# A change to a kernel

A Trainium2 kernel in Tile. Each change is traced through the code before it is run; then its result is given, and at the end why.

## The inputs

From the reference program:

~~~python
kernel_name = 'mk_sandwich_d2_jaxref_r8_966fe1'
~~~

The reference program's inputs, by name, type and shape:

~~~text
L0_attn_hidden_states: float32 [2, 512, 512]
L0_attn_W_in: float32 [2048, 512]
L0_attn_conv_w: float32 [1024, 4]
L0_attn_conv_b: float32 [1024]
L0_attn_W_x: float32 [64, 1024]
L0_attn_W_dt: float32 [1024, 32]
L0_attn_b_dt: float32 [1024]
L0_attn_A_log: float32 [1024, 16]
L0_attn_D: float32 [1024]
L0_attn_W_out: float32 [512, 1024]
L0_ffn_gate_qweight: int32 [64, 1376]
L0_ffn_gate_scales: float16 [4, 1376]
L0_ffn_gate_zeros: int32 [4, 172]
L0_ffn_up_qweight: int32 [64, 1376]
L0_ffn_up_scales: float16 [4, 1376]
L0_ffn_up_zeros: int32 [4, 172]
L0_ffn_down_qweight: int32 [172, 512]
L0_ffn_down_scales: float16 [11, 512]
L0_ffn_down_zeros: int32 [11, 64]
L1_attn_Wq: float32 [512, 16, 32]
L1_attn_bq: float32 [16, 32]
L1_attn_Wk: float32 [512, 16, 1]
L1_attn_bk: float32 [16, 1]
L1_attn_Wv: float32 [512, 16, 1]
L1_attn_bv: float32 [16, 1]
L1_ffn_gate_w: float32 [512, 8]
L1_ffn_up_w: float32 [512, 1024]
L1_ffn_down_w: float32 [1024, 512]
L1_ffn_fc1_w: float32 [512, 256]
L1_ffn_fc2_w: float32 [256, 512]
L1_ffn_expert_w: float32 [256, 256]
L1_ffn_ln_gamma: float32 [512]
L1_ffn_ln_beta: float32 [512]
~~~

## The kernel

This version passes the check below.

~~~python
from contextlib import ExitStack
import concourse.bass as bass
import concourse.tile as tile
from concourse import mybir
from concourse.bass import ts
from concourse.masks import make_identity
from concourse._compat import with_exitstack
F32 = mybir.dt.float32
F32R = mybir.dt.float32r
F16 = mybir.dt.float16
I32 = mybir.dt.int32
AF = mybir.ActivationFunctionType
ALU = mybir.AluOpType
AX = mybir.AxisListType
PSUM = bass.MemoryType.PSUM
DRAM = bass.MemoryType.DRAM
P = 128
B = 2
S = 512
H = 512
KH = H // P
TU = 256
TT = TU // P
NU = B * S // TU
UB = S // TU
TB = S // P
HIST = 4
NW = HIST + TU
D_IN = 1024
NCH = D_IN // P
N_ST = 16
R_DT = 32
N_SSM = R_DT + 2 * N_ST
KCONV = 4
NQ = NCH // 2
NG = 4
TG = P // NG
NGR = N_ST // NG
NRUN = TU // TG
K_DT = 3 * R_DT + 2
INTER = 1376
PACK = 8
IC = [min(P, INTER - i * P) for i in range((INTER + P - 1) // P)]
NP = (len(IC) + 1) // 2
SPLIT = 6
HD = 16
NH = 32
INT, LAT, NE = 1024, 256, 8
N2 = 30
WS = 1024
def side_by_side(*runs):
    live = [[g, n, 0] for g, n in runs]
    while live:
        r = min(live, key=lambda r: r[2] / r[1])
        try:
            next(r[0])
            r[2] += 1
        except StopIteration:
            live.remove(r)
@with_exitstack
def tile_sandwich(
    ctx, tc, x_in, W_inT, chan, W_xT, W_dtT, b_dt, W_outT,
    gate_q, gate_s, gate_z, up_q, up_s, up_z, down_q, down_s, down_z,
    Wq, bq, Wk, bk, Wv, bv,
    gate_w, up_w, down_w, fc1_w, fc2_w, expert_wT, ln_gamma, ln_beta, out,
):
    nc = tc.nc
    def pool(scope, name, bufs=1, space=None):
        kw = {"space": space} if space is not None else {"reuse_waits": "tile"}
        return scope.enter_context(tc.tile_pool(name=name, bufs=bufs, **kw))
    def f32(ap):
        return ap.bitcast(F32)
    const = pool(ctx, "const")
    xpool = pool(ctx, "xres")
    stat = pool(ctx, "stat", 2)
    tmp = pool(ctx, "tmp", 7)
    seq = pool(ctx, "seq")
    dram = pool(ctx, "dram", 1, DRAM)
    ps_da = pool(ctx, "psda", 1, PSUM)
    ps_ht = pool(ctx, "psht", 2, PSUM)
    ps_y = pool(ctx, "psy", 1, PSUM)
    ps_mm = pool(ctx, "psmm", 3, PSUM)
    def t2k(name, dt=F32):
        return tmp.tile([P, 512], dt, tag="t2k", name=name)
    def mm(name):
        return ps_mm.tile([P, 512], F32, tag="mm", name=name)
    def mm3(ps, ops):
        n = len(ops)
        for i, (lh, ll, rh, rl) in enumerate(ops):
            nc.tensor.matmul(ps, lh, rh, start=(i == 0), stop=False)
            nc.tensor.matmul(ps, lh, rl, start=False, stop=False)
            nc.tensor.matmul(ps, ll, rh, start=False, stop=(i == n - 1))
    ident = const.tile([P, P], F32, name="ident")
    make_identity(nc, ident)
    mhalf = const.tile([P, 8], F32, name="mhalf")
    nc.gpsimd.memset(mhalf, -0.5)
    phalf = const.tile([P, TB], F32, name="phalf")
    nc.gpsimd.memset(phalf, 0.5)
    place = const.tile([P, TG], F32, name="place")
    nc.vector.tensor_reduce(place, ident.rearrange("p (t n) -> p t n", n=NG), AX.X, ALU.add)
    x = []
    for t in range(B * S // P):
        xt = xpool.tile([P, H], F32, tag=f"x{t}", name=f"x{t}")
        nc.sync.dma_start(out=xt, in_=x_in[ts(t, P), :])
        x.append(xt)
    NCP = KCONV + 2 + N_ST
    ch = const.tile([P, NCH, NCP], F32, name="ch")
    nc.gpsimd.dma_start(out=ch, in_=chan)
    wx = const.tile([P, NCH, N_SSM], F32, name="wx")
    nc.gpsimd.dma_start(out=wx, in_=W_xT.rearrange("(c p) r -> p c r", p=P))
    def moments(srcs, name):
        mv = stat.tile([P, len(srcs), 2], F32, tag=f"mv{len(srcs)}", name=f"mv_{name}", bufs=6)
        for i, s in enumerate(srcs):
            st = stat.tile([P, 6], F32, tag="st", name=f"st_{name}_{i}", bufs=6)
            nc.vector.bn_stats(st, s)
            nc.vector.bn_aggr(mv[:, i, :], st)
        return mv
    def scale_shift(mv, name):
        n = mv.shape[1]
        rs = stat.tile([P, n], F32, tag=f"rs{n}", name=f"rs_{name}", bufs=6)
        nc.vector.tensor_scalar(rs, mv[:, :, 1], 1e-5, None, ALU.add)
        nc.gpsimd.tensor_tensor(rs, rs, mhalf[:, :n], ALU.pow)
        nm = stat.tile([P, n], F32, tag=f"nm{n}", name=f"nm_{name}", bufs=6)
        nc.vector.scalar_tensor_tensor(nm, mv[:, :, 0], -1.0, rs, ALU.mult, ALU.mult)
        return rs, nm
    def normed_T(xs, xh, xl, c0, name):
        for g in range(0, len(xs), 2):
            rs, nm = scale_shift(moments(xs[g : g + 2], f"{name}_{g}"), f"{name}_{g}")
            for j in range(2):
                i = g + j
                xn = t2k(f"xn_{name}_{i}")
                nc.scalar.activation(
                    xn, xs[i], AF.Identity, bias=nm[:, j : j + 1], scale=rs[:, j : j + 1]
                )
                tp = mm(f"tp_{name}_{i}")
                for kc in range(KH):
                    nc.tensor.transpose(tp[:, ts(kc, P)], xn[:, ts(kc, P)], ident)
                tv = tp.rearrange("p (k t) -> p k t", k=KH)
                cols = slice(c0 + i * P, c0 + (i + 1) * P)
                nc.scalar.copy(xh[:, :, cols], tv)
                nc.vector.tensor_sub(xl[:, :, cols], tv, f32(xh[:, :, cols]))
    def add_normed(xt, src, rs, nm, i, name):
        ln = t2k(f"ln_{name}_{i}")
        nc.scalar.activation(ln, src, AF.Identity, bias=nm[:, i : i + 1], scale=rs[:, i : i + 1])
        nc.gpsimd.tensor_add(xt, xt, ln)
    A = const.tile([P, NCH, N_ST], F32, name="A")
    nc.scalar.activation(A, ch[:, :, KCONV + 2 :], AF.Exp)
    nc.vector.tensor_scalar(A, A, -1.0, None, ALU.mult)
    diagD = const.tile([P, NCH, P], F32, name="diagD")
    hD = const.tile([P, NCH], F32, name="hD")
    nc.vector.tensor_scalar(hD, ch[:, :, KCONV + 1], 0.5, None, ALU.mult)
    for c in range(NCH):
        nc.scalar.activation(diagD[:, c, :], ident, AF.Copy, scale=hD[:, c : c + 1])
    wdt = const.tile([K_DT, D_IN], F32R, name="wdt")
    part = const.tile([P, 2], F32, name="part")
    nc.gpsimd.memset(part[:, 0:1], 1.0)
    nc.gpsimd.memset(part[64:, 0:1], 0.0)
    nc.gpsimd.memset(part[96:97, 0:1], 1.0)
    nc.vector.tensor_scalar(part[:, 1:2], part[:, 0:1], -1.0, 1.0, ALU.mult, ALU.add)
    def prep_dt():
        for i in range(2):
            cs = ts(i, 512)
            wf = t2k(f"wdtf{i}")
            for r in range(3):
                nc.sync.dma_start(out=wf[r * R_DT : (r + 1) * R_DT, :], in_=W_dtT[:, cs])
            for r in range(2):
                nc.sync.dma_start(out=wf[96 + r : 97 + r, :], in_=b_dt[cs].unsqueeze(0))
            w_ = wf[:K_DT, :]
            hi = t2k(f"wdth{i}", F32R)[:K_DT, :]
            nc.vector.tensor_copy(hi, w_)
            nc.vector.tensor_sub(w_, w_, f32(hi))
            nc.vector.tensor_scalar(w_, w_, part[:K_DT, 1:2], None, ALU.mult)
            nc.vector.scalar_tensor_tensor(
                wdt[:, cs], f32(hi), part[:K_DT, 0:1], w_, ALU.mult, ALU.add
            )
    das = []
    for i in range(2):
        da = ps_da.tile([P, 2, TU], F32, tag=f"da{i}", name=f"da{i}")
        nc.vector.memset(da[:, :, 0:1], 0.0)
        das.append(da)
    da_i = [0]
    u_dram, g_dram, z_dram = {}, {}, {}
    hist, xT, u0 = {}, {}, []
    def p0x(k, w, wip):
        first = k * TU % S == 0
        xh = wip.tile([P, KH, NW], F32R, tag="pxh", name=f"pxh{k}")
        xl = wip.tile([P, KH, NW], F32R, tag="pxl", name=f"pxl{k}")
        xT[k] = (xh, xl)
        normed_T(x[k * TT : (k + 1) * TT], xh, xl, HIST, f"m{k}")
        if first:
            for t_ in (xh, xl):
                nc.gpsimd.memset(f32(t_[:, :, 0:HIST]), 0.0)
        else:
            for t_, h_ in zip((xh, xl), hist[k - 1]):
                nc.gpsimd.tensor_copy(t_[:, :, 0:HIST], f32(h_))
        if (k + 1) * TU % S:
            hist[k] = []
            for t_, nm in ((xh, "h"), (xl, "l")):
                h_ = wip.tile([P, KH, HIST], F32R, tag=f"hist{nm}", name=f"hist{nm}{k}")
                nc.gpsimd.tensor_copy(h_, f32(t_[:, :, TU : TU + HIST]))
                hist[k].append(h_)
        yield
        u_dram[k] = []
        for j in range(NQ):
            cv = t2k(f"cv{k}_{j}")
            for i in range(2):
                c = 2 * j + i
                ps = mm(f"px{k}_{c}")
                wh, wl = w["x"][j]
                mm3(
                    ps[:, :NW],
                    [
                        (wh[:, q, ts(i, P)], wl[:, q, ts(i, P)], xh[:, q, :], xl[:, q, :])
                        for q in range(KH)
                    ],
                )
                o = cv[:, ts(i, TU)]
                nc.scalar.activation(
                    o, ps[:, 1 : 1 + TU], AF.Identity,
                    bias=ch[:, c, KCONV : KCONV + 1], scale=ch[:, c, 0:1],
                )
                for q in range(1, KCONV):
                    nc.vector.scalar_tensor_tensor(
                        o, ps[:, 1 + q : 1 + q + TU], ch[:, c, q : q + 1], o, ALU.mult, ALU.add
                    )
                yield
            th = t2k(f"cth{k}_{j}")
            nc.scalar.activation(th, cv, AF.Tanh, scale=0.5)
            u = seq.tile([P, 512], F32, tag="u", name=f"u{k}_{j}", bufs=4)
            nc.vector.scalar_tensor_tensor(u, th, 1.0, cv, ALU.add, ALU.mult)
            ud = dram.tile([P, 512], F32, tag=f"ud{k}_{j}", name=f"ud{k}_{j}")
            nc.sync.dma_start(out=ud, in_=u)
            u_dram[k].append(ud)
            if k == 0:
                u0.append(u)
            yield
    def p0g(k, w):
        xh, xl = xT[k]
        g_dram[k] = []
        for h in range(2):
            gd = dram.tile([P, TT, 512], F32, tag=f"gd{k}_{h}", name=f"gd{k}_{h}")
            for i in range(TT):
                ps = mm(f"pg{k}_{i}_{h}")
                wh, wl = w["g"][h]
                cols = slice(HIST + i * P, HIST + (i + 1) * P)
                mm3(
                    ps,
                    [(xh[:, q, cols], xl[:, q, cols], wh[:, q, :], wl[:, q, :]) for q in range(KH)],
                )
                th = t2k(f"gth{k}_{i}_{h}")
                nc.scalar.activation(th, ps, AF.Tanh, scale=0.5)
                nc.vector.scalar_tensor_tensor(th, th, 1.0, ps, ALU.add, ALU.mult)
                nc.sync.dma_start(out=gd[:, i, :], in_=th)
                yield
            g_dram[k].append(gd)
    cx = {}
    def load_u(k, q, name):
        u = seq.tile([P, 512], F32, tag="u", name=f"{name}{k}_{q}", bufs=4)
        nc.sync.dma_start(out=u, in_=u_dram[k][q])
        return u
    def p0b(k):
        us = u0 if k == 0 else [load_u(k, q, "ub") for q in range(NQ)]
        uv = [u.rearrange("p (c t) -> p c t", c=2) for u in us]
        ps = mm(f"psm{k}")
        for i in range(TT):
            for c in range(NCH):
                nc.tensor.matmul(
                    ps[:, ts(i, N_SSM)], uv[c // 2][:, c % 2, ts(i, P)], wx[:, c, :],
                    start=(c == 0), stop=(c == NCH - 1),
                )
        sm = stat.tile([P, TT, N_SSM], F32, tag="sm", name=f"sm{k}")
        nc.scalar.activation(
            sm, ps[:, : TT * N_SSM].rearrange("p (i r) -> p i r", i=TT), AF.Copy, scale=0.5
        )
        sq = stat.tile([P, TT, N_SSM], F32, tag="sq", name=f"sq{k}", bufs=1)
        nc.gpsimd.tensor_mul(sq, sm, sm)
        ss = stat.tile([P, 3, TT], F32, tag="ss", name=f"ss{k}")
        parts = [(0, R_DT), (R_DT, R_DT + N_ST), (R_DT + N_ST, N_SSM)]
        for j, (lo, hi) in enumerate(parts):
            nc.vector.tensor_reduce(ss[:, j, :], sq[:, :, lo:hi], AX.X, ALU.add)
            nc.vector.tensor_scalar(ss[:, j, :], ss[:, j, :], 1.0 / (hi - lo), 1e-6, ALU.mult, ALU.add)
        sf = ss.rearrange("p j i -> p (j i)")
        nc.gpsimd.tensor_tensor(sf, sf, mhalf[:, : 3 * TT], ALU.pow)
        for j, (lo, hi) in enumerate(parts):
            nc.gpsimd.tensor_mul(
                sm[:, :, lo:hi], sm[:, :, lo:hi],
                ss[:, j, :].unsqueeze(2).to_broadcast([P, TT, hi - lo]),
            )
        yield
        bd = dram.tile([2 * NGR, TU, NG], F32, tag=f"bd{k}", name=f"bd{k}")
        for i in range(TT):
            nc.sync.dma_start(
                out=bd[:, ts(i, P), :].rearrange("g t n -> t g n"),
                in_=sm[:, i, R_DT:].rearrange("p (g n) -> p g n", n=NG),
            )
        cr = stat.tile([NGR * NRUN, P], F32, tag="cr", name=f"cr{k}", bufs=1)
        nc.sync.dma_start(
            out=cr, in_=bd[NGR:].rearrange("g (j t) n -> (g j) (t n)", t=TG)
        )
        tc_ = mm(f"cT{k}")
        nc.tensor.transpose(tc_[:, : NGR * NRUN], cr, ident[: NGR * NRUN, : NGR * NRUN])
        cp = stat.tile([P, NGR, NRUN], F32, tag="cp", name=f"cp{k}")
        nc.scalar.copy(cp, tc_[:, : NGR * NRUN].rearrange("p (g j) -> p g j", g=NGR))
        ts3 = stat.tile([P, TT, K_DT], F32R, tag="ts3", name=f"ts3_{k}", bufs=1)
        nc.gpsimd.memset(f32(ts3[:, :, 96:K_DT]), 1.0)
        nc.vector.tensor_copy(ts3[:, :, 0:R_DT], sm[:, :, 0:R_DT])
        nc.vector.tensor_sub(ts3[:, :, R_DT : 2 * R_DT], sm[:, :, 0:R_DT], f32(ts3[:, :, 0:R_DT]))
        nc.vector.tensor_copy(ts3[:, :, 2 * R_DT : 3 * R_DT], f32(ts3[:, :, 0:R_DT]))
        tt_ = mm(f"tsT{k}")
        for i in range(TT):
            nc.tensor.transpose(tt_[:K_DT, ts(i, P)], f32(ts3[:, i, :]), ident)
        tsT = stat.tile([K_DT, TU], F32R, tag="tsT", name=f"tsT{k}")
        nc.scalar.copy(tsT, tt_[:K_DT, :TU])
        cx[k] = {"dt": [], "du": [], "cp": cp, "bd": bd, "tsT": tsT}
        yield
    def p0dt(k, q):
        u = u0[q] if k == 0 else load_u(k, q, "ud")
        ps = mm(f"pv{k}_{q}")
        for i in range(2):
            nc.tensor.matmul(
                ps[:, ts(i, TU)], wdt[:, ts(2 * q + i, P)], cx[k]["tsT"], start=True, stop=True
            )
        e = t2k(f"e{k}_{q}")
        nc.scalar.activation(e, ps, AF.Abs)
        nc.scalar.activation(e, e, AF.Exp, scale=-1.0)
        lg = t2k(f"lg{k}_{q}")
        nc.scalar.activation(lg, e, AF.Ln, bias=1.0)
        dt = seq.tile([P, 2, TU], F32, tag="dt", name=f"dt{k}_{q}", bufs=4)
        df = dt.rearrange("p c t -> p (c t)")
        nc.vector.scalar_tensor_tensor(df, ps, 0.0, lg, ALU.max, ALU.add)
        nc.vector.tensor_scalar(lg, e, 1.0, 1.0, ALU.add, ALU.subtract)
        nc.gpsimd.tensor_sub(e, e, lg)
        nc.gpsimd.tensor_add(df, df, e)
        du = seq.tile([P, 2, TU], F32, tag="du", name=f"du{k}_{q}", bufs=4)
        nc.vector.scalar_tensor_tensor(
            du.rearrange("p c t -> p (c t)"), u, 0.5, df, ALU.mult, ALU.mult
        )
        cx[k]["dt"].append(dt)
        cx[k]["du"].append(du)
    carry = {}
    def scan(k):
        s = cx[k]
        first = k * TU % S == 0
        last = (k + 1) * TU % S == 0
        z_dram[k] = []
        if not last:
            carry[k] = seq.tile([P, NCH, N_ST], F32, tag="carry", name=f"carry{k}")
        if not first:
            ek = seq.tile([P, NCH, N_ST], F32, tag="ek", name=f"ek{k}")
        brs, csts = [], []
        for g in range(NGR):
            br = seq.tile([P, TU, NG], F32, tag="br", name=f"br{k}_{g}", bufs=4)
            nc.sync.dma_start(out=br, in_=s["bd"][g].partition_broadcast(P))
            brs.append(br)
            cst = seq.tile([P, NRUN, TG], F32, tag="cst", name=f"cst{k}_{g}", bufs=5)
            sh = [P, NRUN, TG]
            nc.gpsimd.tensor_mul(
                cst, place.unsqueeze(1).to_broadcast(sh), s["cp"][:, g, :].unsqueeze(2).to_broadcast(sh)
            )
            csts.append(cst)
        for q in range(NQ):
            dt, du = s["dt"][q], s["du"][q]
            cs = slice(2 * q, 2 * q + 2)
            u = load_u(k, q, "uy")
            y = ps_y.tile([P, TT, 2 * P], F32, tag="y", name=f"y{k}_{q}")
            for i in range(TT):
                for c in range(2):
                    nc.tensor.matmul(
                        y[:, i, ts(c, P)], u[:, c * TU + i * P : c * TU + (i + 1) * P],
                        diagD[:, 2 * q + c, :], start=(i == 0 and c == 0), stop=False,
                        skip_group_check=True,
                    )
            if not first:
                eq = ek[:, cs, :]
                nc.gpsimd.tensor_mul(eq, A[:, cs, :], dt[:, :, 0:1].to_broadcast([P, 2, N_ST]))
                nc.scalar.activation(eq, eq, AF.Exp)
                nc.gpsimd.tensor_mul(eq, eq, carry[k - 1][:, cs, :])
            for g in range(NGR):
                ns = slice(g * NG, (g + 1) * NG)
                bx = seq.tile([P, 2, TU, NG], F32, tag="bx", name=f"bx{k}_{q}_{g}", bufs=2)
                for c in range(2):
                    nc.gpsimd.tensor_mul(
                        bx[:, c], du[:, c, :].unsqueeze(2).to_broadcast([P, TU, NG]), brs[g]
                    )
                if not first:
                    nc.gpsimd.tensor_add(bx[:, :, 0, :], bx[:, :, 0, :], ek[:, cs, ns])
                for n in range(NG):
                    da = das[da_i[0] % 2]
                    da_i[0] += 1
                    for c in range(2):
                        nc.scalar.activation(
                            da[:, c, 1:], dt[:, c, 1:], AF.Exp,
                            scale=A[:, 2 * q + c, g * NG + n : g * NG + n + 1],
                        )
                    flat = bx[:, :, :, n].rearrange("p c t -> p (c t)")
                    nc.vector.tensor_tensor_scan(
                        flat, da.rearrange("p c t -> p (c t)"), flat, 0.0, ALU.mult, ALU.add
                    )
                yield
                if not last:
                    nc.gpsimd.tensor_copy(carry[k][:, cs, ns], bx[:, :, TU - 1, :])
                for i in range(TT):
                    hxs = []
                    for j in range(2):
                        ht = ps_ht.tile([P, 2, 2 * P], F32, tag="ht", name=f"ht{k}_{q}_{g}_{i}_{j}")
                        for r in range(2):
                            t0 = i * P + (2 * j + r) * TG
                            for c in range(2):
                                nc.tensor.transpose(
                                    ht[:, r, ts(c, P)],
                                    bx[:, c, t0 : t0 + TG, :].rearrange("p t n -> p (t n)"), ident,
                                )
                        hx = seq.tile([P, 2, 2 * P], F32, tag="hx", name=f"hx{k}_{q}_{g}_{i}_{j}", bufs=2)
                        nc.scalar.copy(hx, ht)
                        hxs.append(hx)
                    for j in range(2):
                        for r in range(2):
                            b = 2 * j + r
                            nc.tensor.matmul(
                                y[b * TG : (b + 1) * TG, i, :], csts[g][:, i * (P // TG) + b, :],
                                hxs[j][:, r, :], start=False,
                                stop=(g == NGR - 1 and i == TT - 1),
                                skip_group_check=True,
                            )
                yield
            gt = t2k(f"g{k}_{q}")
            gv = gt.rearrange("p (i d) -> p i d", i=TT)
            nc.sync.dma_start(out=gv, in_=g_dram[k][q // 2][:, :, ts(q % 2, 2 * P)])
            nc.vector.tensor_mul(gv, gv, y)
            zd = dram.tile([P, 512], F32, tag=f"zd{k}_{q}", name=f"zd{k}_{q}")
            nc.sync.dma_start(out=zd, in_=gt)
            z_dram[k].append(zd)
            if k + 1 < NU:
                p0dt(k + 1, q)
            yield
    chunks = {}
    def split_to_dram(key, i, src, st, eng):
        if i == 0:
            chunks[key] = [
                dram.tile([P, WS], F32, tag=f"{nm}_{key}", name=f"{nm}_{key}") for nm in "hl"
            ]
        hi = st.tile([P, 512], F32R, tag="phi", name=f"phi_{key}_{i}", bufs=2)
        nc.scalar.copy(hi, src)
        eng.tensor_sub(src, src, f32(hi))
        for d, t_ in zip(chunks[key], (f32(hi), src)):
            nc.sync.dma_start(out=d[:, ts(i, 512)], in_=t_)
    def prep(st):
        def plain(key, part):
            for i in range(2):
                w = st.tile([P, 512], F32, tag="pw", name=f"pw_{key}_{i}")
                src, k = part(i)
                nc.sync.dma_start(out=w.rearrange("p (k n) -> p k n", k=k), in_=src)
                split_to_dram(key, i, w, st, nc.gpsimd)
                yield
        def rows(key, W, k0):
            return plain(key, lambda i: (
                W[(k0 + i) * P : (k0 + i + 1) * P, :].rearrange("(k p) n -> p k n", p=P), 1,
            ))
        def cols(key, W, c0):
            return plain(key, lambda i: (
                W[i * 2 * P : (i + 1) * 2 * P, c0 : c0 + 256].rearrange("(k p) n -> p k n", p=P), 2,
            ))
        for j in range(4):
            yield from rows(f"wo{j}", W_outT, 2 * j)
        shift = st.tile([P, 1], I32, tag="shift", name="shift", bufs=1)
        nc.gpsimd.iota(shift, pattern=[[0, 1]], base=0, channel_multiplier=4)
        nc.vector.tensor_scalar(shift, shift, 28, None, ALU.bitwise_and)
        zd = {}
        for nm, zr in (("g", gate_z), ("u", up_z), ("d", down_z)):
            ng, nz = zr.shape
            r = ng * nz // 8
            zi = st.tile([r, 8], I32, tag="zi", name=f"zi_{nm}")
            nc.sync.dma_start(
                out=zi, in_=zr.rearrange("g n -> (g n)").rearrange("(r w) -> r w", w=8)
            )
            zu = st.tile([r, 8, PACK], I32, tag="zu", name=f"zu_{nm}")
            for j in range(PACK):
                nc.vector.tensor_scalar(
                    zu[:, :, j], zi, 4 * j, 15, ALU.logical_shift_right, ALU.bitwise_and
                )
            zf = st.tile([r, 8, PACK], F16, tag="zf", name=f"zf_{nm}")
            nc.vector.tensor_scalar(zf, zu, 1.0, None, ALU.add)
            z = dram.tile([ng, nz * PACK], F16, tag=f"z_{nm}", name=f"z_{nm}")
            nc.sync.dma_start(
                out=z.rearrange("g n -> (g n)").rearrange("(r w) -> r w", r=r),
                in_=zf.rearrange("r w e -> r (w e)"),
            )
            zd[nm] = z
            yield
        def gptq(key, qw, sc, z, g0, ng, c0, w):
            cs = slice(c0, c0 + w)
            n = WS // ng
            hg = ng // 2
            total = qw.shape[0] * PACK
            for i in range(2):
                q = st.tile([P, hg, n], I32, tag="pw", name=f"q_{key}_{i}")
                s = st.tile([P, hg, n], F16, tag="s", name=f"s_{key}_{i}", bufs=2)
                zz = st.tile([P, hg, n], F16, tag="z", name=f"z_{key}_{i}", bufs=2)
                wf = f32(q)
                gs = [g0 + i * hg + g for g in range(hg)]
                rows = [max(0, min(P, total - g * P)) for g in gs]
                if w < n or min(rows) < P:
                    nc.gpsimd.memset(q, 0)
                    nc.gpsimd.memset(s, 0.0)
                    nc.gpsimd.memset(zz, 0.0)
                for g, r in zip(range(hg), rows):
                    if r:
                        r0 = gs[g] * P // PACK
                        nc.sync.dma_start(
                            out=q[:r, g, :w],
                            in_=qw[r0 : r0 + r // PACK, cs].unsqueeze(1).to_broadcast([r // PACK, PACK, w]),
                        )
                if rows[0]:
                    g1 = gs[0] + sum(r > 0 for r in rows)
                    nc.sync.dma_start(out=s[:, :, :w], in_=sc[gs[0] : g1, cs].partition_broadcast(P))
                    nc.sync.dma_start(out=zz[:, :, :w], in_=z[gs[0] : g1, cs].partition_broadcast(P))
                nc.vector.tensor_scalar(
                    q, q, shift, 15, ALU.logical_shift_right, ALU.bitwise_and
                )
                nc.vector.tensor_tensor(wf, q, zz, ALU.subtract)
                nc.vector.tensor_mul(wf, wf, s)
                split_to_dram(key, i, wf.rearrange("p g n -> p (g n)"), st, nc.vector)
                yield
        for j in range(NP):
            w = sum(IC[2 * j : 2 * j + 2])
            yield from gptq(f"fg{j}", gate_q, gate_s, zd["g"], 0, KH, 256 * j, w)
            yield from gptq(f"fu{j}", up_q, up_s, zd["u"], 0, KH, 256 * j, w)
        for j in range(NP):
            yield from gptq(f"fd{j}", down_q, down_s, zd["d"], 2 * j, 2, 0, H)
        for j in range(4):
            yield from cols(f"lu{j}", up_w, 256 * j)
        yield from cols("f1", fc1_w, 0)
        wex = t2k("wex").rearrange("p (k m) -> p k m", k=LAT // P)
        nc.sync.dma_start(out=wex, in_=expert_wT.rearrange("(k p) m -> p k m", p=P))
        wf2 = []
        for q in range(LAT // P):
            t_ = t2k(f"wf2_{q}")
            nc.sync.dma_start(out=t_, in_=fc2_w[ts(q, P), :])
            wf2.append(t_)
        for i in range(LAT // P):
            ps = mm(f"pw2_{i}")
            for q in range(LAT // P):
                nc.tensor.matmul(
                    ps, wex[:, q, ts(i, P)], wf2[q], start=(q == 0), stop=(q == LAT // P - 1)
                )
            w2 = st.tile([P, 512], F32, tag="pw", name=f"w2_{i}")
            nc.vector.tensor_copy(w2, ps)
            split_to_dram("f2", i, w2, st, nc.gpsimd)
            yield
        for j in range(4):
            yield from rows(f"ld{j}", down_w, 2 * j)
    w48 = [const.tile([P, KH, 3 * HD], F32R, name=f"w48{i}") for i in "hl"]
    wgt = [const.tile([P, KH, NE], F32R, name=f"wgt{i}") for i in "hl"]
    b48 = const.tile([P, 3 * HD], F32, name="b48")
    def prep_small(st):
        wf = t2k("w48f")[:, : KH * 3 * HD].rearrange("p (k d) -> p k d", k=KH)
        nc.sync.dma_start(out=wf[:, :, HD : 2 * HD], in_=Wk.rearrange("(k p) d -> p k d", p=P))
        nc.sync.dma_start(out=wf[:, :, 2 * HD :], in_=Wv.rearrange("(k p) d -> p k d", p=P))
        bqt = t2k("bqt").rearrange("p (d h) -> p d h", d=HD)
        nc.sync.dma_start(out=bqt, in_=bq.partition_broadcast(P))
        nc.sync.dma_start(out=b48[:, HD : 2 * HD], in_=bk.partition_broadcast(P))
        nc.sync.dma_start(out=b48[:, 2 * HD :], in_=bv.partition_broadcast(P))
        for q in range(KH):
            wq = t2k(f"wq{q}").rearrange("p (d h) -> p d h", d=HD)
            nc.sync.dma_start(out=wq, in_=Wq[ts(q, P)])
            nc.vector.tensor_reduce(wf[:, q, 0:HD], wq, AX.X, ALU.add)
        nc.vector.tensor_reduce(b48[:, 0:HD], bqt, AX.X, ALU.add)
        yield
        gf = st.tile([P, KH, NE], F32, tag="gf", name="gf", bufs=1)
        nc.sync.dma_start(out=gf, in_=gate_w.rearrange("(k p) e -> p k e", p=P))
        for (hi, lo), f in ((w48, wf), (wgt, gf)):
            nc.vector.tensor_copy(hi, f)
            nc.vector.tensor_sub(lo, f, f32(hi))
        yield
    class Mem:
        def __init__(self, st, n, wide=True, spare=False):
            self.st, self.n, self.wide, self.spare, self.i = st, n, wide, spare, 0
        def weights(self, shape, name):
            self.i += 1
            if self.spare and self.i % 2:
                t_ = seq.tile([P, 2] + shape[1:], F32R, tag="bx", name=f"ws_{name}", bufs=2)
                return t_[:, 0], t_[:, 1]
            pl, tag, bufs = (seq, "br", 4) if self.spare else (self.st, "ws", 8)
            return [pl.tile(shape, F32R, tag=tag, name=f"ws{i}_{name}", bufs=bufs) for i in "hl"]
        def pair(self, name):
            if self.spare:
                return [
                    seq.tile([P, 512], F32R, tag=tag, name=f"{name}{i}", bufs=4)
                    for i, tag in (("h", "u"), ("l", "dt"))
                ]
            return [self.st.tile([P, 512], F32R, tag="pr", name=f"{name}{i}", bufs=14) for i in "hl"]
        def wide_pair(self, name):
            if self.wide:
                return [
                    self.st.tile([P, KH, self.n], F32R, tag=f"x{i}", name=f"x{i}_{name}") for i in "hl"
                ]
            tag = "xl" if self.spare else "xh"
            t_ = self.st.tile([P, 2, KH, self.n], F32R, tag=tag, name=f"x_{name}")
            return t_[:, 0], t_[:, 1]
        def row(self, name):
            pl, tag, bufs = (seq, "hx", 2) if self.spare else (self.st, "half", 4)
            return pl.tile([P, H], F32, tag=tag, name=name, bufs=bufs)
        def row16(self, name):
            pl, tag, bufs = (seq, "cst", 5) if self.spare else (self.st, "pr", 14)
            return pl.tile([P, H], F16, tag=tag, name=name, bufs=bufs)
    def post(us, mem, gam, bet):
        t0 = us[0] * TT
        xs = x[t0 : (us[-1] + 1) * TT]
        nt = len(xs)
        n = nt * P
        per = 512 // n
        b = us[0]
        def load(key, shape):
            r = mem.weights(shape, f"{key}_{b}")
            for d, t_ in zip(chunks[key], r):
                nc.sync.dma_start(
                    out=f32(t_), in_=d.rearrange("p (a b) -> p a b", a=shape[1])
                )
            return r
        def normed(name):
            xh, xl = mem.wide_pair(f"{name}{b}")
            normed_T(xs, xh, xl, 0, f"{name}{b}")
            return xh, xl
        def first(w, i, cnt, m, name):
            wh, wl = w
            ps = mm(name)
            for s_ in range(cnt):
                cs = slice((i + s_) * P, (i + s_) * P + m)
                mm3(
                    ps[:m, ts(s_, n)],
                    [(wh[:, q, cs], wl[:, q, cs], xh[:, q, :], xl[:, q, :]) for q in range(KH)],
                )
            return ps[:m, : cnt * n]
        def inner(hi, lo, cnt, m, e):
            return [(hi[:, ts(s_, n)], lo[:, ts(s_, n)], m, e + s_) for s_ in range(cnt)]
        def second(srcs, ws, i, name):
            ps = mm(name)
            mm3(
                ps,
                [
                    (
                        h[:m, ts(i, P)], l[:m, ts(i, P)],
                        ws[c // 2][0][:m, c % 2, :], ws[c // 2][1][:m, c % 2, :],
                    )
                    for h, l, m, c in srcs
                ],
            )
            return ps
        for k in us:
            srcs = []
            for q in range(NQ):
                z = t2k(f"z{k}_{q}")
                nc.sync.dma_start(out=z, in_=z_dram[k][q])
                tp = mm(f"pz{k}_{q}")
                for c in range(2):
                    for i in range(TT):
                        nc.tensor.transpose(
                            tp[:, c * TU + i * P : c * TU + (i + 1) * P],
                            z[:, i * TU + c * P : i * TU + (c + 1) * P], ident,
                        )
                hi, lo = mem.pair(f"zT{k}_{q}")
                nc.scalar.activation(hi, tp, AF.Copy, scale=0.5)
                nc.vector.scalar_tensor_tensor(lo, tp, 0.5, f32(hi), ALU.mult, ALU.subtract)
                for c in range(2):
                    srcs.append((hi[:, ts(c, TU)], lo[:, ts(c, TU)], P, 2 * q + c))
                yield
            wo = [load(f"wo{j}", [P, 2, H]) for j in range(4)]
            pss = []
            for i in range(TT):
                pss.append(second(srcs, wo, i, f"po{k}_{i}"))
                yield
            rs, nm = scale_shift(moments(pss, f"mo{k}"), f"mo{k}")
            for i in range(TT):
                add_normed(x[k * TT + i], pss[i], rs, nm, i, f"mo{k}")
            yield
        xh, xl = normed("f")
        yield
        its, parts = [], []
        o16s = []
        for j in range(NP):
            wg, wu = load(f"fg{j}", [P, KH, 2 * P]), load(f"fu{j}", [P, KH, 2 * P])
            ms = IC[2 * j : 2 * j + 2]
            for i in range(0, len(ms), per):
                e, m = 2 * j + i, ms[i]
                cnt = min(per, len(ms) - i)
                pg = first(wg, i, cnt, m, f"pfg{b}_{e}")
                yield
                pu = first(wu, i, cnt, m, f"pfu{b}_{e}")
                yield
                th = t2k(f"fth{b}_{e}")[:m, : cnt * n]
                nc.scalar.activation(th, pg, AF.Tanh, scale=0.5)
                nc.vector.scalar_tensor_tensor(th, th, 1.0, pg, ALU.add, ALU.mult)
                nc.vector.scalar_tensor_tensor(th, th, 0.5, pu, ALU.mult, ALU.mult)
                hi, lo = mem.pair(f"it{b}_{e}")
                nc.scalar.copy(hi[:m, : cnt * n], th)
                nc.gpsimd.tensor_sub(lo[:m, : cnt * n], th, f32(hi[:m, : cnt * n]))
                its += inner(hi, lo, cnt, m, e)
                yield
            if 2 * j + 2 == SPLIT or j == NP - 1:
                ws = {c: load(f"fd{c}", [P, 2, H]) for c in sorted({e // 2 for *_, e in its})}
                for i in range(nt):
                    ps = second(its, ws, i, f"fo{b}_{i}_{j}")
                    if j < NP - 1:
                        t_ = mem.row(f"fp{b}_{i}")
                        nc.scalar.copy(t_, ps)
                        parts.append(t_)
                    else:
                        o16 = mem.row16(f"o16_{b}_{i}")
                        nc.vector.tensor_add(o16, parts[i], ps)
                        o16s.append(o16)
                    yield
                its = []
        mv = moments(o16s, f"fo{b}")
        mv16 = stat.tile([P, nt, 2], F16, tag=f"mv16_{nt}", name=f"mv16_{b}")
        nc.vector.tensor_copy(mv16, mv)
        ve = stat.tile([P, nt], F16, tag=f"ve{nt}", name=f"ve{b}")
        nc.vector.tensor_scalar(ve, mv16[:, :, 1], 1.0013580322265625e-05, None, ALU.add)
        sd16 = stat.tile([P, nt], F16, tag=f"sd16_{nt}", name=f"sd16_{b}")
        nc.gpsimd.tensor_tensor(sd16, ve, phalf[:, :nt], ALU.pow)
        rs = stat.tile([P, nt], F32, tag=f"rs16_{nt}", name=f"rs16_{b}")
        nc.vector.reciprocal(rs, sd16)
        for i, o16 in enumerate(o16s):
            nc.vector.tensor_scalar(o16, o16, mv16[:, i, 0:1], None, ALU.subtract)
            nc.vector.tensor_scalar(o16, o16, rs[:, i : i + 1], None, ALU.mult)
            nc.gpsimd.tensor_add(xs[i], xs[i], o16)
        yield
        xh, xl = normed("a")
        yield
        for g in range(0, nt, 2):
            ps = mm(f"pqkv{b}_{g}")
            for i in range(2):
                cols = ts(g + i, P)
                mm3(
                    ps[:, i * 64 : i * 64 + 3 * HD],
                    [(xh[:, q, cols], xl[:, q, cols], w48[0][:, q, :], w48[1][:, q, :]) for q in range(KH)],
                )
            qkv = stat.tile([P, 2, 3 * HD], F32, tag="qkv", name=f"qkv{b}_{g}")
            nc.vector.tensor_add(
                qkv, ps[:, :128].rearrange("p (i d) -> p i d", i=2)[:, :, : 3 * HD],
                b48.unsqueeze(1).to_broadcast([P, 2, 3 * HD]),
            )
            yield
            qv, kv, vv = (qkv[:, :, j * HD : (j + 1) * HD] for j in range(3))
            full = [P, 2, HD, HD]
            ends = stat.tile([P, 2, 2], F32, tag="ends", name=f"ends{b}_{g}")
            nc.vector.tensor_reduce(ends[:, 0, :], kv, AX.X, ALU.max)
            nc.vector.tensor_reduce(ends[:, 1, :], kv, AX.X, ALU.min)
            m2 = stat.tile([P, 2, 2, HD], F32, tag="m2", name=f"m2{b}_{g}")
            for j in range(2):
                nc.vector.tensor_mul(
                    m2[:, j], qv, ends[:, j, :].unsqueeze(2).to_broadcast([P, 2, HD])
                )
            mx = stat.tile([P, 2, HD], F32, tag="mx", name=f"mx{b}_{g}")
            nc.vector.tensor_max(mx, m2[:, 0], m2[:, 1])
            sc = t2k(f"sc{b}_{g}").rearrange("p (i d e) -> p i d e", i=2, d=HD)
            nc.gpsimd.tensor_mul(
                sc, qv.unsqueeze(3).to_broadcast(full), kv.unsqueeze(2).to_broadcast(full)
            )
            nc.vector.tensor_sub(sc, sc, mx.unsqueeze(3).to_broadcast(full))
            nc.scalar.activation(sc, sc, AF.Exp, scale=HD**-0.5)
            den = stat.tile([P, 2, HD], F32, tag="den", name=f"den{b}_{g}")
            nc.vector.tensor_reduce(den, sc, AX.X, ALU.add)
            nc.vector.reciprocal(den, den)
            nc.gpsimd.tensor_mul(sc, sc, vv.unsqueeze(2).to_broadcast(full))
            o = stat.tile([P, 2, HD], F32, tag="ao", name=f"ao{b}_{g}")
            nc.vector.tensor_reduce(o, sc, AX.X, ALU.add)
            nc.vector.tensor_mul(o, o, den)
            rs, nm = scale_shift(moments([o[:, i, :] for i in range(2)], f"ao{b}_{g}"), f"ao{b}_{g}")
            for i in range(2):
                nc.scalar.activation(
                    o[:, i, :], o[:, i, :], AF.Identity, bias=nm[:, i : i + 1], scale=rs[:, i : i + 1]
                )
                xv = xs[g + i].rearrange("p (d h) -> p d h", h=NH)
                nc.gpsimd.tensor_add(xv, xv, o[:, i, :].unsqueeze(2).to_broadcast([P, HD, NH]))
            yield
        xh, xl = normed("l")
        yield
        ps = mm(f"plg{b}")
        for i in range(nt):
            cols = ts(i, P)
            mm3(
                ps[:, i * NE : (i + 1) * NE],
                [(xh[:, q, cols], xl[:, q, cols], wgt[0][:, q, :], wgt[1][:, q, :]) for q in range(KH)],
            )
        lg = stat.tile([P, nt, NE], F32, tag=f"lg{nt}", name=f"lg{b}")
        nc.scalar.copy(lg, ps[:, : nt * NE].rearrange("p (i e) -> p i e", i=nt))
        rw = stat.tile([P, nt], F32, tag=f"rw{nt}", name=f"rw{b}")
        for i in range(nt):
            top = stat.tile([P, 8], F32, tag="top", name=f"top{b}_{i}")
            nc.vector.max(top, lg[:, i, :])
            nc.vector.tensor_add(rw[:, i : i + 1], top[:, 0:1], top[:, 1:2])
        yield
        w = load("f1", [P, KH, 2 * P])
        lat = []
        for i in range(0, 2, per):
            ps = first(w, i, per, P, f"pf1_{b}_{i}")
            hi, lo = mem.pair(f"lat{b}_{i}")
            nc.scalar.copy(hi, ps)
            nc.vector.tensor_sub(lo, ps, f32(hi))
            lat += inner(hi, lo, per, P, i)
            yield
        wf2 = [load("f2", [P, 2, H])]
        os = []
        for i in range(nt):
            ps = second(lat, wf2, i, f"pr{b}_{i}")
            o = mem.row(f"lo{b}_{i}")
            nc.scalar.activation(o, ps, AF.Copy, scale=rw[:, i : i + 1])
            os.append(o)
            yield
        hid = []
        for j in range(4):
            w = load(f"lu{j}", [P, KH, 2 * P])
            for i in range(0, 2, per):
                e = 2 * j + i
                ps = first(w, i, per, P, f"plu{b}_{e}")
                r = t2k(f"hr{b}_{e}")
                nc.scalar.activation(r, ps, AF.Relu)
                nc.vector.scalar_tensor_tensor(r, ps, 0.0, r, ALU.max, ALU.mult)
                hi, lo = mem.pair(f"hid{b}_{e}")
                nc.scalar.copy(hi, r)
                nc.gpsimd.tensor_sub(lo, r, f32(hi))
                hid += inner(hi, lo, per, P, e)
                yield
            if j % 2:
                ws = {c: load(f"ld{c}", [P, 2, H]) for c in (j - 1, j)}
                for i, o in enumerate(os):
                    ps = second(hid, ws, i, f"pd{b}_{i}_{j}")
                    nc.vector.tensor_add(o, o, ps)
                    yield
                hid = []
        for g in range(0, nt, 2):
            og = os[g : g + 2]
            rs, nm = scale_shift(moments(og, f"lo{b}_{g}"), f"lo{b}_{g}")
            for i, o in enumerate(og):
                nc.scalar.activation(o, o, AF.Identity, bias=nm[:, i : i + 1], scale=rs[:, i : i + 1])
                nc.gpsimd.tensor_mul(o, o, gam)
                nc.gpsimd.tensor_add(o, o, bet)
            yield
            rs, nm = scale_shift(moments(og, f"lx{b}_{g}"), f"lx{b}_{g}")
            for i, o in enumerate(og):
                t = t0 + g + i
                add_normed(x[t], o, rs, nm, i, f"lx{b}_{g}")
                nc.sync.dma_start(out=out[ts(t, P), :], in_=x[t])
            yield
    def chain(*gens):
        for g in gens:
            yield from g
    def some(g, n):
        for _ in range(n):
            try:
                next(g)
            except StopIteration:
                return
            yield
    def run(*gens):
        side_by_side((chain(*gens), 1))
    with ExitStack() as early:
        wip = pool(early, "wip")
        st = pool(early, "prep", 3)
        w = {"x": [], "g": []}
        def load_win(e0, parts, name):
            for hi, lo, j in parts:
                for q in range(2):
                    ft = st.tile([P, 2, 256], F32, tag="pw", name=f"{name}{j}_{q}")
                    c0 = e0 + 256 * j
                    nc.sync.dma_start(
                        out=ft,
                        in_=W_inT[2 * q * P : 2 * (q + 1) * P, c0 : c0 + 256].rearrange(
                            "(k p) n -> p k n", p=P
                        ),
                    )
                    ks = slice(2 * q, 2 * q + 2)
                    nc.scalar.copy(hi[:, ks, :], ft)
                    nc.vector.tensor_sub(lo[:, ks, :], ft, f32(hi[:, ks, :]))
        for j in range(NQ):
            w["x"].append([wip.tile([P, KH, 256], F32R, name=f"wix{i}{j}") for i in "hl"])
        for h in range(2):
            w["g"].append([wip.tile([P, KH, 512], F32R, name=f"wig{i}{h}") for i in "hl"])
        load_win(0, [(hi, lo, j) for j, (hi, lo) in enumerate(w["x"])], "wix")
        prep_dt()
        run(p0x(0, w, wip), p0b(0))
        for q in range(NQ):
            p0dt(0, q)
        load_win(
            D_IN,
            [
                (hi[:, :, ts(j, 256)], lo[:, :, ts(j, 256)], 2 * h + j)
                for h, (hi, lo) in enumerate(w["g"]) for j in range(2)
            ],
            "wig",
        )
        pr = chain(prep_small(st), prep(st))
        run(p0g(0, w))
        side_by_side(
            (chain(p0x(1, w, wip), p0b(1)), 11),
            (some(pr, 10), 10),
        )
        side_by_side(
            (scan(0), 36),
            (chain(p0g(1, w), p0x(2, w, wip), p0b(2), p0g(2, w)), 25),
            (some(pr, 40), 40),
        )
        side_by_side(
            (scan(1), 36),
            (chain(p0x(3, w, wip), p0b(3), p0g(3, w)), 20),
            (pr, 40),
        )
    late = ctx.enter_context(ExitStack())
    st = pool(late, "late")
    gam = st.tile([P, H], F32, name="gam")
    nc.sync.dma_start(out=gam, in_=ln_gamma.partition_broadcast(P))
    bet = st.tile([P, H], F32, name="bet")
    nc.sync.dma_start(out=bet, in_=ln_beta.partition_broadcast(P))
    p2 = post([2], Mem(st, TU, wide=False), gam, bet)
    side_by_side(
        (chain(scan(2), scan(3)), 72),
        (chain(post([0, 1], Mem(st, S), gam, bet), some(p2, N2)), 95 + N2),
    )
    side_by_side((post([3], Mem(st, TU, wide=False, spare=True), gam, bet), 60), (p2, 60 - N2))
def kernel(**inputs):
    import numpy as np
    import concourse.bacc as bacc
    from concourse.bass_utils import run_bass_kernel_spmd
    a = {k: np.asarray(v) for k, v in inputs.items()}
    m, f, t, l = "L0_attn_", "L0_ffn_", "L1_attn_", "L1_ffn_"
    def per_channel(v):
        return v.reshape(NCH, P, -1).transpose(1, 0, 2)
    chan = np.concatenate(
        [per_channel(a[m + k]) for k in ("conv_w", "conv_b", "D", "A_log")], axis=2
    )
    given = {
        "x_in": a[m + "hidden_states"].reshape(B * S, H),
        "W_inT": a[m + "W_in"].T,
        "chan": chan,
        "W_xT": a[m + "W_x"].T,
        "W_dtT": a[m + "W_dt"].T,
        "b_dt": a[m + "b_dt"],
        "W_outT": a[m + "W_out"].T,
        "gate_q": a[f + "gate_qweight"], "gate_s": a[f + "gate_scales"], "gate_z": a[f + "gate_zeros"],
        "up_q": a[f + "up_qweight"], "up_s": a[f + "up_scales"], "up_z": a[f + "up_zeros"],
        "down_q": a[f + "down_qweight"], "down_s": a[f + "down_scales"], "down_z": a[f + "down_zeros"],
        "Wq": a[t + "Wq"], "bq": a[t + "bq"],
        "Wk": a[t + "Wk"][:, :, 0], "bk": a[t + "bk"][:, 0],
        "Wv": a[t + "Wv"][:, :, 0], "bv": a[t + "bv"][:, 0],
        "gate_w": a[l + "gate_w"], "up_w": a[l + "up_w"], "down_w": a[l + "down_w"],
        "fc1_w": a[l + "fc1_w"], "fc2_w": a[l + "fc2_w"], "expert_wT": a[l + "expert_w"].T,
        "ln_gamma": a[l + "ln_gamma"], "ln_beta": a[l + "ln_beta"],
    }
    nc = bacc.Bacc("TRN2", target_bir_lowering=False, num_devices=1)
    arrays, args = {}, []
    for name, v in given.items():
        v = np.ascontiguousarray(v)
        arrays[f"in_{name}"] = v
        args.append(
            nc.dram_tensor(f"in_{name}", v.shape, mybir.dt.from_np(v.dtype), kind="ExternalInput").ap()
        )
    args.append(nc.dram_tensor("out_0", (B * S, H), F32, kind="ExternalOutput").ap())
    with tile.TileContext(nc, schedule_with_timeline_sim=True) as tc:
        tile_sandwich(tc, *args)
    r = run_bass_kernel_spmd(nc, [arrays], core_ids=[0])
    return r.results[0]["out_0"].reshape(B, S, H)
~~~

## The check

Each version is built for the chip and then run in the instruction-level simulator with its race detector on. The run must end, and the outputs must be finite and agree with the reference within bounds. A version can fail by a data race, a semaphore race, a deadlock, NaN or inf, wrong values, a read of memory that it has not written, or a refusal by the build. The simulator fills memory that was never written with NaN and refuses most reads of bytes that still belong to an earlier tile. Tile gives a tile its slot at its first write; tiles of one tag take their slots in the order in which the code first writes them, while other ready work may be reordered; a deadlock over slots is found when the kernel is built. The race detector takes semaphore waits and drains, with what follows from them, as order. Queue order serves between TensorE's matmuls and transposes, except in the row-tile case below; on another engine it does not order a compute instruction's write after an earlier compute instruction's read, whatever the distance. It also counts as data races, when nothing orders them, two engines on one PSUM bank and 32-partition quadrant, reads included; two matmuls from different row tiles of one tiling mode into one bank and quadrant; and two Pool instructions in which different Q7 cores both read or both write the same 16 partitions, the cores being counted from each operand's start partition. A wait on an engine's compute instruction covers its earlier compute instructions. Most reads of SBUF or PSUM bytes last written under another tensor's name are refused, padding included.

## Change 1, to the kernel above

~~~diff
--- before.py
+++ after.py
@@ -46,7 +46,7 @@
 HD = 16
 NH = 32
 INT, LAT, NE = 1024, 256, 8
-N2 = 30
+N2 = 20
 WS = 1024
 def side_by_side(*runs):
     live = [[g, n, 0] for g, n in runs]
@@ -916,7 +916,7 @@
         (chain(scan(2), scan(3)), 72),
         (chain(post([0, 1], Mem(st, S), gam, bet), some(p2, N2)), 95 + N2),
     )
-    side_by_side((post([3], Mem(st, TU, wide=False, spare=True), gam, bet), 60), (p2, 60 - N2))
+    side_by_side((post([3], Mem(st, TU, wide=False, spare=True), gam, bet), 60), (p2, max(1, 60 - N2)))
 def kernel(**inputs):
     import numpy as np
     import concourse.bacc as bacc
~~~

### Trace

1. Hunk 1: `N2 = 30` becomes `N2 = 20`. This cuts the steps of `p2 = post([2], ...)` taken by `some(p2, N2)` and makes that run's weight `95 + N2` = 115. Hunk 2: `60 - N2` becomes `max(1, 60 - N2)` = 40 (before, 30). No shape, tag, index or DRAM tensor changes. Only the code order of p2 against scan(2), scan(3) and post([3]) moves, so the shared tags matter: `mm` (3 PSUM slots), `t2k` (7), and the stat tags.

2. Is `max(1, 40)` a hazard? It equals 40 and only guards a division. Nothing else hangs on it.

3. Where does p2 pause? With us=[2], nt=2, n=256, per=2. Steps 1-4 are the z transposes, 5-6 the `po` tiles, 7 moments and `add_normed`, 8 `normed("f")`. Each j then yields three times: pg, pu, th. j=0 is 9-11, j=1 is 12-14, j=2 is 15-17. `2 * j + 2 == SPLIT` adds 18-19. Step 20 is j=3's `pg = first(...)`. The old 30 ended after j=3,4,5 (nine steps) and the last two `second` steps: 8+18+4=30, a point with no PSUM tile held. At 20 the pause holds one `mm` tile, pg of j=3.

4. Does p2 read z_dram[2] before scan(2) fills it? p2 starts after post([0, 1]) in the chain, and p2's code runs no earlier relative to that chain's fraction in any material way: post([0, 1]) has about 95 steps of 115, fraction near 0.83, while scan(2) ends at 36/72. This closes.

5. Do p2 and post([3]) share weight or operand slots? p2 uses `ws`, `pr`, `half`, `xh`; post([3]) has `spare=True` and uses `bx`, `br`, `u`, `dt`, `hx`, `cst`, `xl`. Those are disjoint. Shared are `mm`, `t2k` and stat tags. `rw2`, held longest, has 2 slots for two users.

6. Order of the last `side_by_side`, a = post([3]) over 60, b = p2 over 40, ties going to the first entry. a1 (1/60), b1 (1/40), a2, b2 (0.05), a3 (0.05), tie so a4, b3 (0.075), a5 (0.083), b4 (0.1), a6 (0.1), tie so a7, b5, a8, b6.
What those are: b1 = pu j=3, b2 = th j=3, b3 = pg j=4, b4 = pu j=4, b5 = th j=4. a1-a4 = z transposes, a5 = `po3_0`, a6 = `po3_1`, a7 = `scale_shift(moments(pss...))` and `add_normed`.

7. First trips: pg j=3 and pu j=3 hold two slots, pz tiles pass through the third, each read inside its own step. th j=3 (b2) frees both. Does b2's `t2k` tile wait on anything blocked? Only z tiles precede it, and they load by DMA. These trips clear.

8. Middle trip: `mm` first writes run pg j=4 (b3), po3_0 (a5), pu j=4 (b4), po3_1 (a6). Three slots go to the first three; po3_1 must wait for one to be released.
- pg j=4 is read by `nc.scalar.activation(th, pg, AF.Tanh, scale=0.5)` and the next DVE line, in b5.
- pu j=4 is read only after th, in b5.
- po3_0 is read by bn_stats and by `add_normed`'s `nc.scalar.activation(ln, src, ...)`, in a7.

9. Could b5's work simply be taken early? Its th is `t2k`, and a7 comes before b5 in the code with `ln = t2k(...)` twice. Tiles of one tag are first written in code order, so th waits for the first writes of both ln tiles, however many of the 7 slots are free. Each ln needs `rs` and `nm`, formed over both columns of `mv`, whose second column is bn_aggr of po3_1. So ln waits for po3_1.

10. The cycle: po3_1 waits for a slot of pg j=4, pu j=4 or po3_0; pg and pu wait for th; th waits in tag order for ln; po3_0 also waits for ln; ln waits for po3_1. No engine choice breaks it.

11. Did the old order meet this? At 30, p2 had no FFN steps left beside a5-a7; its next steps were attention, whose `mm` tiles are all consumed within a step. So two held po tiles left a third slot rotating. That agrees with its passing.

12. Finding, as a forecast: values, space and legality look untouched, and no new access is unordered. The slot cycle over `mm` and `t2k` follows from the emitted order itself, so the build should find a deadlock before any run.

Verdict before the run: it deadlocks (chance of passing: 6 in 100).

### Result

The version deadlocked.

~~~text
DeadlockException: Deadlock detected!
Tile wsh_fu0_3_8777 (needed by I-8779, InstDMACopy from kernel.py::616) is waiting for a slot of tag 'br' of pool 'seq' (bufs=4); all of that tag's slots are held by wsh_wo1_3_8610, wsh_wo3_3_8617, wsl_wo1_3_8611, wsl_wo3_3_8618.
Tile ws_fg0_3_8774 (needed by I-8775, InstDMACopy from kernel.py::616) is waiting for a slot of tag 'bx' of pool 'seq' (bufs=2); all of that tag's slots are held by ws_wo0_3_8607, ws_wo2_3_8614.
Tile po3_1_8671 (needed by I-8672, InstMatmult from kernel.py::90) is waiting for a slot of tag 'mm' of pool 'psmm' (bufs=3); all of that tag's slots are held by pfg2_8_8582, pfu2_8_8646, po3_0_8621.
Tile wsh_fd5_2_8925 (needed by I-8927, InstDMACopy from kernel.py::616) is waiting for a slot of tag 'ws' of pool 'late' (bufs=8); all of that tag's slots are held by wsh_fd3_2_8917, wsh_fd4_2_8921, wsh_fg5_2_8753, wsh_fu5_2_8757, wsl_fd3_2_8918, wsl_fd4_2_8922, wsl_fg5_2_8754, wsl_fu5_2_8758.
If the tiles on a line above must be live at the same time, raise bufs= for their tag or give some of them another tag.
  line 958, in kernel: with tile.TileContext(nc, schedule_with_timeline_sim=True) as tc:
~~~

## Trying a fix

Steps 8 to 10 found it: the message's `po3_1_8671` waits for tag 'mm' (bufs=3), held by `pfg2_8_8582`, `pfu2_8_8646` and `po3_0_8621`. `N2 = 20` set it off. A repair must take the `po3` pair off `mm`; after scan(3), tag `ht` has two free slots.

~~~diff
--- before.py
+++ after.py
@@ -634,6 +634,6 @@
         def inner(hi, lo, cnt, m, e):
             return [(hi[:, ts(s_, n)], lo[:, ts(s_, n)], m, e + s_) for s_ in range(cnt)]
-        def second(srcs, ws, i, name):
-            ps = mm(name)
+        def second(srcs, ws, i, name, held=False):
+            ps = ps_ht.tile([P, 512], F32, tag="ht", name=name) if held else mm(name)
             mm3(
                 ps,
@@ -668,5 +668,5 @@
             pss = []
             for i in range(TT):
-                pss.append(second(srcs, wo, i, f"po{k}_{i}"))
+                pss.append(second(srcs, wo, i, f"po{k}_{i}", mem.spare))
                 yield
             rs, nm = scale_shift(moments(pss, f"mo{k}"), f"mo{k}")
~~~

Only post([3]) has `spare=True`, and its code follows every scan, so both `po3` tiles fit the two `ht` slots, with PSUM still at eight banks. The remaining risk is two FFN loops asking for four `mm` tiles. The fourth is then a `pu`; the other loop already has both its tiles, and each `th` is first written from `pg` alone, so that loop can finish and release. A pass is likely. Chance of passing: 88 in 100.

The patched version passed the check.

The run confirms that moving the `po3` pair to `ht` cures the fault; the patched version was not run on a chip. `N2 = 20` and the weight of 40 for p2 stay, and `mm` gets no extra order. "A repair must take the `po3` pair off `mm`" is too strong: a pause point that keeps p2's `pg` and `pu` away from the `po3` pair would also do. The forecast's four-tile interleaving was not tested alone.

## Why change 1 failed

Tiles of one tag are first written in code order, so a free `t2k` slot does not let p2's `th` pass the two `ln` tiles emitted before it. The rule comes from the slot allocation, and it ties the `mm` tiles held across a `yield` to the other generator. Before the change, 30 steps paused p2 after the last matmul of its `fd` weights, with no `mm` tile held.

On a chip. The build stops while the instructions are being ordered, so no program exists and nothing reaches a chip.

The trace in hindsight. Steps 8 to 10 decided it, and they hold. The yields were recounted: 8 + 9 + 2 = 19, so step 20 is `pg` of j=3, and 8 + 18 + 4 = 30. The interleaving up to b5 also holds.

Step 1 is false in "Only the code order of p2": the weight, 125 before and 115 now, also moves `post([0, 1])` against the scans. Step 4 takes the weight for a count: `post([0, 1])` has 90 steps, so p2 starts at a fraction near 0.78, not 0.83. That is still past the end of scan(2) at 0.5, so its conclusion stands.

Step 11 is false in "its next steps were attention": step 31 is `moments(o16s, ...)` with the residual add, 32 is `normed("a")`, and only 33 is `pqkv`. Its conclusion stands, since `pqkv` is the one p2 `mm` tile between a5 and a7 there and is read in its own step.

The failing build shows the held `mm` slots, and the patched version passes with the same pause point once the `po3` pair has other slots. The `t2k` order in step 9 is fixed by the code, but the message does not name it.

To carry over. When the interleaving of two generators changes, list the first writes per tag around each tile held across a `yield`, and check whether its release depends, through data or through another tag's order, on a tile still waiting for the same slots.
